# A change to a kernel

A Trainium2 kernel in Tile for eight cores. Each change is traced through the code before it is run; then its result is given, and at the end why.

## The inputs

From the reference program:

~~~python
kernel_name = 'mk_prb_d1_jaxref_r8_b5fa3d'
~~~

The reference program's inputs, by name, type and shape, before any split over the cores:

~~~text
L0_attn_x: bfloat16 [16, 256, 256]
L0_attn_gamma: bfloat16 [256]
L0_attn_beta: bfloat16 [256]
L0_attn_W1: bfloat16 [128, 256]
L0_attn_b1: bfloat16 [128]
L0_attn_W2: bfloat16 [64, 128]
L0_attn_b2: bfloat16 [64]
L0_attn_W3: bfloat16 [1, 64]
L0_attn_b3: bfloat16 [1]
L0_attn_Wqkv: bfloat16 [192, 256]
L0_attn_bqkv: bfloat16 [192]
L0_attn_Wout: bfloat16 [256, 64]
L0_attn_bout: bfloat16 [256]
L0_ffn_router: bfloat16 [256, 8]
L0_ffn_w_up_gate: bfloat16 [8, 256, 352]
L0_ffn_w_down: bfloat16 [8, 176, 256]
L0_ffn_shared_w_up_gate: bfloat16 [256, 1408]
L0_ffn_shared_w_down: bfloat16 [704, 256]
~~~

## The kernel

This version passes the check below.

~~~python
import concourse.bass as bass
from concourse import mybir
F32 = mybir.dt.float32
F16 = mybir.dt.float16
BF = mybir.dt.bfloat16
U16 = mybir.dt.uint16
ALU = mybir.AluOpType
AF = mybir.ActivationFunctionType
AX = mybir.AxisListType
EPS = 1e-5
CAP = 1280
NEG = -3.0e38
def input_shard_spec():
    return {"L0_attn_x": (("core_a", "core_b", "hbm"), None, None)}
def kernel(tc, ins, outs):
    nc = tc.nc
    V, S, G, T, Y = nc.vector, nc.scalar, nc.gpsimd, nc.tensor, nc.sync
    x = ins["L0_attn_x"]
    out = outs[0]
    groups = [list(range(8))]
    from contextlib import ExitStack
    es = ExitStack()
    C = es.enter_context(tc.sbuf_pool(name="const", bufs=1))
    W = es.enter_context(tc.sbuf_pool(name="work", bufs=2))
    PP = es.enter_context(tc.psum_pool(name="pp", bufs=2))
    PM = es.enter_context(tc.psum_pool(name="pm", bufs=3))
    PSM = es.enter_context(tc.psum_pool(name="psm", bufs=1))
    def col(name, n=128):
        return C.tile([n, 1], F32, name=name)
    xt = C.tile([128, 4, 256], BF, name="xt")
    xf = x[:, :, :].rearrange("b (h p) d -> p (b h) d", p=128)
    w1 = C.tile([128, 256], BF, name="w1")
    gb = C.tile([128, 2, 2], BF, name="gb")
    b1b = C.tile([128, 1], BF, name="b1b")
    b2b = C.tile([128, 1], BF, name="b2b")
    b3b = C.tile([128, 1], BF, name="b3b")
    w3b = C.tile([128, 1], BF, name="w3b")
    w2 = C.tile([64, 128], BF, name="w2")
    Y.dma_start(out=xt[:, 0, :], in_=xf[:, 0, :])
    S.dma_start(out=xt[:, 1, :], in_=xf[:, 1, :])
    Y.dma_start(out=w1[:], in_=ins["L0_attn_W1"][:, :])
    with nc.allow_non_contiguous_dma("tiny vectors"):
        S.dma_start(out=gb[:, 0, :], in_=ins["L0_attn_gamma"][:].rearrange("(a p) -> p a", p=128))
        Y.dma_start(out=b1b[:], in_=ins["L0_attn_b1"][:].unsqueeze(1))
        Y.dma_start(out=w2[:], in_=ins["L0_attn_W2"][:, :])
        S.dma_start(out=xt[:, 2:4, :], in_=xf[:, 2:4, :])
        for h in range(2):
            Y.dma_start(out=b2b[64 * h:64 * h + 64, :], in_=ins["L0_attn_b2"][:].unsqueeze(1))
        for h in range(2):
            Y.dma_start(out=w3b[64 * h:64 * h + 64, :], in_=ins["L0_attn_W3"][:, :].rearrange("a b -> b a"))
        Y.dma_start(out=b3b[:], in_=ins["L0_attn_b3"][:].partition_broadcast(128))
        Y.dma_start(out=gb[:, 1, :], in_=ins["L0_attn_beta"][:].rearrange("(a p) -> p a", p=128))
    rt = C.tile([128, 2, 8], BF, name="rt")
    Y.dma_start(out=rt[:], in_=ins["L0_ffn_router"][:, :].rearrange("(a p) e -> p a e", p=128))
    NF = 2112
    wg = C.tile([128, 2, NF], BF, name="wg")
    wu = C.tile([128, 2, NF], BF, name="wu")
    wd = C.tile([128, 17, 256], BF, name="wd")
    wug = ins["L0_ffn_w_up_gate"]
    sug = ins["L0_ffn_shared_w_up_gate"]
    for a in range(2):
        Y.dma_start(out=wg[:, a, 1408:NF], in_=sug[128 * a:128 * a + 128, 0:704])
        Y.dma_start(out=wu[:, a, 1408:NF], in_=sug[128 * a:128 * a + 128, 704:1408])
    wqkv = C.tile([64, 3, 256], BF, name="wqkv")
    Y.dma_start(out=wqkv[:], in_=ins["L0_attn_Wqkv"][:, :].rearrange("(t f) d -> f t d", f=64))
    bkv = C.tile([128, 3, 4], BF, name="bkv")
    with nc.allow_non_contiguous_dma("tiny vectors"):
        for g in range(8):
            Y.dma_start(
                out=bkv[16 * g:16 * g + 16, :, :],
                in_=ins["L0_attn_bqkv"][:].rearrange("(t s c) -> s t c", t=3, s=16))
    wo = C.tile([128, 2, 64], BF, name="wo")
    Y.dma_start(out=wo[:], in_=ins["L0_attn_Wout"][:, :].rearrange("(a p) k -> p a k", p=128))
    bo = C.tile([128, 256], BF, name="bo")
    Y.dma_start(out=bo[:], in_=ins["L0_attn_bout"][:].partition_broadcast(128))
    for a in range(2):
        Y.dma_start(out=wg[:, a, 0:1408].rearrange("p (e i) -> p e i", e=8),
                    in_=wug[:, 128 * a:128 * a + 128, 0:176].rearrange("e p i -> p e i"))
        Y.dma_start(out=wu[:, a, 0:1408].rearrange("p (e i) -> p e i", e=8),
                    in_=wug[:, 128 * a:128 * a + 128, 176:352].rearrange("e p i -> p e i"))
    Y.dma_start(out=wd[:, 0:11, :],
                in_=ins["L0_ffn_w_down"][:, :, :].rearrange("e i d -> (e i) d").rearrange("(t p) d -> p t d", p=128))
    Y.dma_start(out=wd[:, 11:16, :],
                in_=ins["L0_ffn_shared_w_down"][0:640, :].rearrange("(t p) d -> p t d", p=128))
    Y.dma_start(out=wd[0:64, 16, :], in_=ins["L0_ffn_shared_w_down"][640:704, :])
    PEe = mybir.EngineType.PE
    pe_order = ExitStack()
    pe_order.enter_context(tc.manual_schedule(engines={PEe}))
    setup = tc.manual_schedule(engines={mybir.EngineType.DVE, mybir.EngineType.Activation, mybir.EngineType.Pool})
    setup.__enter__()
    ones = C.tile([128, 128], F32, name="ones")
    V.memset(ones[:], 1.0)
    dum = C.tile([128, 1], F32, name="dum")
    S.activation(out=dum[:], in_=ones[:, 0:1], func=AF.Sqrt)
    idf = C.tile([128, 128], F32, name="idf")
    G.affine_select(out=idf[:], in_=ones[:], pattern=[[-1, 128]], compare_op=ALU.is_equal,
                    fill=0.0, base=0, channel_multiplier=1)
    idb = C.tile([128, 128], BF, name="idb")
    V.tensor_copy(out=idb[:], in_=idf[:])
    i2 = C.tile([128, 64], F16, name="i2")
    id16 = C.tile([128, 128], F16, name="id16")
    nid16 = C.tile([128, 128], F16, name="nid16")
    gmask = C.tile([128, 128], F16, name="gmask")
    ndiag = C.tile([128, 2, 256], F32, name="ndiag")
    one256 = W.tile([128, 256], F32, name="one256", tag="xh")
    onesb = C.tile([128, 128], BF, name="onesb")
    rtri = C.tile([128, 8, 8], F32, name="rtri")
    ltri = C.tile([128, 128], BF, name="ltri")
    wqz = C.tile([128, 2, 4, 240], F16, name="wqz")
    b3 = col("b3")
    V.tensor_copy(out=i2[0:64, :], in_=idf[0:64, 0:64])
    V.tensor_copy(out=i2[64:128, :], in_=idf[64:128, 64:128])
    V.tensor_copy(out=id16[:], in_=idf[:])
    V.tensor_scalar(out=nid16[:], in0=idf[:], scalar1=-1.0, scalar2=None, op0=ALU.mult)
    V.memset(one256[:], 1.0)
    V.memset(onesb[:], 1.0)
    gbf = C.tile([128, 2, 2], F32, name="gbf")
    G.tensor_copy(out=gbf[:, 0, :], in_=gb[:, 0, :])
    b1 = col("b1"); G.tensor_copy(out=b1[:], in_=b1b[:])
    b2 = col("b2"); G.tensor_copy(out=b2[:], in_=b2b[:])
    w3 = C.tile([128, 2], F16, name="w3")
    G.memset(w3[:], 0.0)
    G.tensor_copy(out=w3[0:64, 0:1], in_=w3b[0:64, :])
    G.tensor_copy(out=w3[64:128, 1:2], in_=w3b[64:128, :])
    for ih in range(2):
        G.affine_select(out=ndiag[:, ih, :], in_=one256[:], pattern=[[-1, 256]], compare_op=ALU.not_equal,
                        fill=0.0, base=128 * ih, channel_multiplier=1)
    gm1 = W.tile([128, 128], F32, name="gm1", tag="gm1", bufs=1)
    G.affine_select(out=gm1[:], in_=ones[:], pattern=[[-16, 8], [0, 16]], compare_op=ALU.is_ge,
                    fill=0.0, base=0, channel_multiplier=1)
    G.affine_select(out=gmask[:], in_=gm1[:], pattern=[[16, 8], [0, 16]], compare_op=ALU.is_ge,
                    fill=0.0, base=15, channel_multiplier=-1)
    G.affine_select(out=ltri[:], in_=ones[:], pattern=[[1, 128]], compare_op=ALU.is_gt,
                    fill=0.0, base=0, channel_multiplier=-1)
    G.affine_select(out=rtri[:].rearrange("p a b -> p (a b)"), in_=ones[:, 0:64], pattern=[[1, 8], [-1, 8]],
                    compare_op=ALU.is_gt, fill=0.0, base=0, channel_multiplier=0)
    pool_last = G.memset(wqz[:], 0.0)
    def mm(name, p=128, n=512, dt=F32):
        return PM.tile([p, n], dt, name=name, tag="mm")
    xht = C.tile([128, 2, 512], F32, name="xht")
    hneg = C.tile([128, 512], F32, name="hneg")
    hd = C.tile([128, 512, 2], F16, name="hd")
    u16 = C.tile([128, 512], F16, name="u16")
    c16 = C.tile([128, 512], F16, name="c16")
    mv = C.tile([128, 4, 2], F32, name="mv")
    rat = C.tile([128, 4], F32, name="rat")
    rp = C.tile([128, 2, 2, 2], F32, name="rp")
    sq = C.tile([128, 2, 2, 2], F32, name="sq")
    w1g = C.tile([128, 2, 128], F32, name="w1g")
    w2t = C.tile([128, 128], F16, name="w2t")
    w2n = C.tile([128, 64], F16, name="w2n")
    anchors = []
    def ln(b):
        st = W.tile([128, 2, 6], F32, name="st", tag="st")
        ve = W.tile([128, 2, 2], F32, name="ve", tag="ve")
        for v in range(2):
            u = 2 * b + v
            V.bn_stats(out=st[:, v, :], in_=xt[:, u, :])
            V.bn_aggr(out=mv[:, u, :], in_=st[:, v, :])
        m_ = mv[:, 2 * b:2 * b + 2, :]
        V.tensor_scalar(out=ve[:, :, 0:1], in0=m_[:, :, 1:2], scalar1=EPS, scalar2=None, op0=ALU.add)
        V.tensor_scalar(out=ve[:, :, 1:2], in0=m_[:, :, 1:2], scalar1=1.0 + EPS,
                        scalar2=EPS * EPS, op0=ALU.mult, op1=ALU.add)
        S.activation(out=sq[:, b], in_=ve[:], func=AF.Sqrt)
        V.reciprocal(out=rp[:, b], in_=sq[:, b])
        yield
        xh = W.tile([128, 2, 256], F32, name="xh", tag="xh")
        ps = mm(f"pxh{b}")
        for v in range(2):
            u = 2 * b + v
            V.tensor_scalar(out=xh[:, v, :], in0=xt[:, u, :], scalar1=mv[:, u, 0:1], scalar2=rp[:, b, v, 1:2],
                            op0=ALU.subtract, op1=ALU.mult)
            for a in range(2):
                T.transpose(out=ps[:, 256 * a + 128 * v:256 * a + 128 * v + 128],
                            in_=xh[:, v, 128 * a:128 * a + 128], identity=idf[:])
        yield
        bc = slice(256 * b, 256 * b + 256)
        V.tensor_copy(out=xht[:, 0, bc], in_=ps[:, 0:256])
        S.activation(out=xht[:, 1, bc], in_=ps[:, 256:512], func=AF.Copy)
        yield
        ps = mm(f"ph{b}", n=256)
        for a in range(2):
            T.matmul(out=ps[:], lhsT=w1g[:, a, :], rhs=xht[:, a, bc], start=(a == 0), stop=(a == 1))
        anchors.append(S.activation(out=u16[:, bc], in_=ps[:], func=AF.Identity, bias=b1[:], scale=1.0))
        anchors.append(V.tensor_scalar(out=hneg[:, bc], in0=ps[:], scalar1=-1.0, scalar2=None, op0=ALU.mult))
    def hid2(b):
        bc = slice(256 * b, 256 * b + 256)
        S.activation(out=hd[:, bc, :], in_=hneg[:, bc].unsqueeze(2).broadcast_to([128, 256, 2]), func=AF.Copy,
                     scale=-1.0)
        yield
        ps = mm(f"pc{b}", n=256)
        T.matmul(out=ps[:], lhsT=w2t[:], rhs=u16[:, bc], start=True, stop=True)
        S.activation(out=c16[:, bc], in_=ps[:], func=AF.Identity, bias=b2[:], scale=1.0)
        yield
        V.scalar_tensor_tensor(out=c16[64:128, bc], in0=ps[64:128, :], scalar=b2[64:128, :], in1=c16[64:128, bc],
                               op0=ALU.add, op1=ALU.subtract)
    g0 = ln(0)
    next(g0)
    ps = mm("pw1", dt=BF, n=1024)
    for a in range(2):
        T.transpose(out=ps[:, 128 * a:128 * a + 128], in_=w1[:, 128 * a:128 * a + 128], identity=idb[:])
    for a in range(2):
        S.activation(out=w1g[:, a, :], in_=ps[:, 128 * a:128 * a + 128], func=AF.Copy, scale=gbf[:, 0, a:a + 1])
    for _ in g0:
        pass
    ps = mm("pw2", dt=BF, n=1024)
    T.transpose(out=ps[:, 0:64], in_=w2[:], identity=idb[0:64, 0:64])
    S.activation(out=w2t[:].rearrange("p (a f) -> p a f", a=2),
                 in_=ps[:, 0:64].unsqueeze(1).broadcast_to([128, 2, 64]), func=AF.Copy)
    S.activation(out=w2n[:], in_=ps[:, 0:64], func=AF.Copy, scale=-1.0)
    for _ in hid2(0):
        pass
    setup.__exit__(None, None, None)
    for a_ in (anchors[0], anchors[1], pool_last):
        es.enter_context(tc.issue_after(getattr(a_, "ins", a_)))
    def rows_ts(b, j0, pat):
        pt = W.tile([128, 8, 256], F16, name="pt", tag="pt", bufs=6)
        bc = slice(256 * b, 256 * b + 256)
        for rr, e in enumerate(pat):
            j = 256 * b + j0 + rr
            if e == "A":
                S.activation(out=pt[:, rr, :], in_=u16[:, bc], func=AF.Relu, bias=hneg[:, j:j + 1], scale=1.0)
            else:
                (G if e == "P" else V).tensor_scalar(out=pt[:, rr, :], in0=u16[:, bc], scalar1=hneg[:, j:j + 1],
                                                     scalar2=0.0, op0=ALU.add, op1=ALU.max)
        return pt
    def rows_s(c0, n, j0, nj):
        pt = W.tile([128, nj, n], F16, name="pts", tag="pts", bufs=4)
        G.tensor_tensor(out=pt[:], in0=u16[:, c0:c0 + n].unsqueeze(1).broadcast_to([128, nj, n]),
                        in1=hd[:, j0:j0 + nj, 0:1].broadcast_to([128, nj, n]), op=ALU.subtract)
        return pt
    def rows_s2(pt):
        V.tensor_scalar(out=pt[:], in0=pt[:], scalar1=0.0, scalar2=None, op0=ALU.max)
        return pt
    def rows_tt(c0, n, j0, nj):
        pt = W.tile([128, nj, n], F16, name="pt", tag="pt", bufs=6)
        V.tensor_tensor(
            out=pt[:].rearrange("p j (i c) -> p j i c", c=2),
            in0=u16[:, c0:c0 + n].rearrange("p (i c) -> p i c", c=2).unsqueeze(1).broadcast_to([128, nj, n // 2, 2]),
            in1=hd[:, j0:j0 + nj, :].unsqueeze(2).broadcast_to([128, nj, n // 2, 2]), op=ALU.min)
        return pt
    def layer2(pt, n, c0=None):
        m = 512 // n
        pp = PP.tile([128, 1024], F32, name="pp", tag="pp")
        ptv = pt[:].rearrange("p (s t) i -> p t s i", t=2)
        if c0 is not None:
            for bk in range(2):
                for t in range(2):
                    T.matmul(out=pp[64 * t:64 * t + 64, 512 * bk:512 * bk + 512], lhsT=i2[:],
                             rhs=c16[:, c0:c0 + n].unsqueeze(1).broadcast_to([128, m, n]), start=True, stop=False)
        for bk in range(2):
            for t in range(2):
                T.matmul(out=pp[64 * t:64 * t + 64, 512 * bk:512 * bk + 512],
                         lhsT=w2t[:, 0:64] if c0 is None else w2n[:],
                         rhs=ptv[:, t, m * bk:m * bk + m, :], start=(c0 is None), stop=True)
        q = W.tile([128, 1024], F16, name="q", tag="q", bufs=5)
        if c0 is None:
            S.activation(out=q[:], in_=pp[:], func=AF.Relu, bias=b2[:], scale=1.0)
        else:
            S.activation(out=q[:], in_=pp[:], func=AF.Relu)
        return q
    def layer3(q, n, simp, j0, ih=0):
        for c in range(8):
            if n == 256:
                dst = simp[:, c % 2, j0 + 2 * (c // 2):j0 + 2 * (c // 2) + 2]
            else:
                dst = simp[:, ih, j0 + 2 * c:j0 + 2 * c + 2]
            T.matmul(out=dst, lhsT=q[:, 128 * c:128 * c + 128], rhs=w3[:], start=True, stop=True)
    base = C.tile([128, 4, 256], F32, name="base")
    xn0 = C.tile([128, 4, 256], BF, name="xn0")
    x0tb = C.tile([128, 2, 512], BF, name="x0tb")
    bcf = C.tile([128, 2, 4], F32, name="bcf")
    call = C.tile([128, 8, 8], F32, name="call")
    ee = C.tile([128, 4, 8], F32, name="ee")
    pos = C.tile([128, 4, 8], F32, name="pos")
    def x0():
        for u in range(4):
            V.tensor_scalar(out=xn0[:, u, :], in0=xt[:, u, :], scalar1=mv[:, u, 0:1],
                            scalar2=rp[:, u // 2, u % 2, 0:1], op0=ALU.subtract, op1=ALU.mult)
        rr = rp[:, :, :, 0:1].rearrange("p a b c -> p (a b c)")
        V.tensor_tensor(out=rat[:], in0=rr, in1=sq[:, :, :, 1:2].rearrange("p a b c -> p (a b c)"), op=ALU.mult)
        V.tensor_scalar(out=bcf[:, 0, :], in0=rr, scalar1=1.0, scalar2=None, op0=ALU.add)
        V.scalar_tensor_tensor(out=bcf[:, 1, :], in0=mv[:, :, 0], scalar=-1.0, in1=rr, op0=ALU.mult, op1=ALU.mult)
        V.tensor_copy(out=b3[:], in_=b3b[:])
        yield
        ps = mm("px0", dt=BF, n=1024)
        for a in range(2):
            for u in range(4):
                o = 512 * a + 128 * u
                T.transpose(out=ps[:, o:o + 128], in_=xn0[:, u, 128 * a:128 * a + 128], identity=idb[:])
        for a in range(2):
            S.activation(out=x0tb[:, a, :], in_=ps[:, 512 * a:512 * a + 512], func=AF.Copy)
    def base0():
        for u in range(4):
            G.tensor_scalar(out=base[:, u, :], in0=xt[:, u, :], scalar1=bcf[:, 0, u:u + 1],
                            scalar2=bcf[:, 1, u:u + 1], op0=ALU.mult, op1=ALU.add)
            yield
    cbp = C.tile([128, 11, 512], BF, name="cbp")
    cbd = nc.dram_tensor("cbd", [8, 512], BF)
    def router():
        rtf = C.tile([128, 2, 8], F32, name="rtf")
        V.tensor_copy(out=rtf[:], in_=rt[:])
        lg = C.tile([128, 4, 8], F32, name="lg")
        ps = mm("plg")
        for u in range(4):
            for a in range(2):
                T.matmul(out=ps[:, 8 * u:8 * u + 8], lhsT=xht[:, a, 128 * u:128 * u + 128], rhs=rtf[:, a, :],
                         start=(a == 0), stop=(a == 1))
        for u in range(4):
            V.tensor_scalar(out=lg[:, u, :], in0=ps[:, 8 * u:8 * u + 8], scalar1=rat[:, u:u + 1], scalar2=None,
                            op0=ALU.mult)
        top = C.tile([128, 4, 8], F32, name="top")
        rep = C.tile([128, 4, 8], F32, name="rep")
        for u in range(4):
            V.max(out=top[:, u, :], in_=lg[:, u, :])
        vfix = C.tile([128, 4, 8], F32, name="vfix")
        V.memset(vfix[:], NEG)
        V.tensor_copy(out=vfix[:, :, 0:2], in_=top[:, :, 0:2])
        for u in range(4):
            V.match_replace(out=rep[:, u, :], in_to_replace=vfix[:, u, :], in_values=lg[:, u, :], imm_value=NEG)
        sel01 = C.tile([128, 4, 8], F32, name="sel01")
        V.tensor_tensor(out=sel01[:], in0=rep[:], in1=lg[:], op=ALU.not_equal)
        selb = C.tile([128, 4, 8], BF, name="selb")
        V.tensor_copy(out=selb[:], in_=sel01[:])
        le = C.tile([128, 4, 8], F32, name="le")
        es_ = C.tile([128, 4], F32, name="es_")
        V.tensor_tensor(out=es_[:], in0=top[:, :, 0], in1=top[:, :, 1], op=ALU.add)
        V.scalar_tensor_tensor(out=le[:], in0=es_[:].unsqueeze(2).broadcast_to([128, 4, 8]), scalar=-0.5, in1=lg[:],
                               op0=ALU.mult, op1=ALU.add)
        S.activation(out=ee[:], in_=le[:], func=AF.Tanh)
        V.tensor_scalar(out=ee[:], in0=ee[:], scalar1=1.0, scalar2=0.5, op0=ALU.add, op1=ALU.mult)
        V.tensor_tensor(out=ee[:], in0=ee[:], in1=sel01[:], op=ALU.mult)
        yield
        yield
        ps = mm("ppos")
        for u in range(4):
            T.matmul(out=ps[:, 8 * u:8 * u + 8], lhsT=ltri[:], rhs=selb[:, u, :], start=True, stop=(u == 0))
            for k in range(u):
                T.matmul(out=ps[:, 8 * u:8 * u + 8], lhsT=onesb[:], rhs=selb[:, k, :], start=False, stop=(k == u - 1))
        for k in range(4):
            T.matmul(out=ps[:, 32:40], lhsT=onesb[:], rhs=selb[:, k, :], start=(k == 0), stop=(k == 3))
        V.tensor_copy(out=pos[:].rearrange("p u e -> p (u e)"), in_=ps[:, 0:32])
        cmine = C.tile([128, 8], F32, name="cmine")
        V.tensor_copy(out=cmine[:], in_=ps[:, 32:40])
        with tc.collective(replica_groups=groups, shared_outs=[call[:]], sems=1) as cc:
            (rs,) = cc.sems
            cc.remote_dma_broadcast_einops(call[:], cmine[:], remote_sem=rs, repeat="R p f -> S p R f")
            cc.wait_inc(rs, 16, acquire=[call[:]])
    def comb():
        pid = nc.vector.partition_id()
        cm = C.tile([128, 8, 8], F32, name="cm")
        V.tensor_tensor(out=cm[:], in0=call[:],
                        in1=rtri[:, bass.ds(pid, 1), :].rearrange("p a r -> p (a r)").unsqueeze(2).broadcast_to([128, 8, 8]),
                        op=ALU.mult)
        cb = C.tile([128, 8], F32, name="cb")
        V.tensor_reduce(out=cb[:], in_=cm[:].rearrange("p r e -> p e r"), axis=AX.X, op=ALU.add)
        V.tensor_tensor(out=pos[:], in0=pos[:], in1=cb[:].unsqueeze(1).broadcast_to([128, 4, 8]), op=ALU.add)
        V.scalar_tensor_tensor(out=ee[:], in0=pos[:], scalar=float(CAP), in1=ee[:], op0=ALU.is_lt, op1=ALU.mult)
        cbt = C.tile([8, 512], BF, name="cbt")
        yield
        ps = mm("pct", p=8)
        for u in range(4):
            T.transpose(out=ps[:, 128 * u:128 * u + 128], in_=ee[:, u, :], identity=idf[:])
        V.tensor_copy(out=cbt[:], in_=ps[:])
        yield
        Y.dma_start(out=cbd[:, :], in_=cbt[:])
        for e in range(8):
            lo = 176 * e
            while lo < 176 * e + 176:
                ft, p = lo // 128, lo % 128
                n = min(128 - p, 176 * e + 176 - lo)
                Y.dma_start(out=cbp[p:p + n, ft, :], in_=cbd[e, :].partition_broadcast(n))
                lo += n
    xnt16 = C.tile([128, 2, 512], F16, name="xnt16")
    bkvf = C.tile([128, 3, 4], F32, name="bkvf")
    wkr = C.tile([128, 2, 2, 4, 128], F16, name="wkr")
    kvt = C.tile([128, 2, 256, 8], F16, name="kvt")
    qq = C.tile([128, 4, 16, 4], F16, name="qq")
    wox = C.tile([128, 2, 4, 128], BF, name="wox")
    wor = C.tile([128, 4, 256], BF, name="wor")
    def tables_w():
        V.tensor_copy(out=gbf[:, 1, :], in_=gb[:, 1, :])
        V.tensor_copy(out=bkvf[:], in_=bkv[:])
        V.tensor_scalar(out=bkvf[:, 0, :], in0=bkvf[:, 0, :], scalar1=2.0 ** -0.5, scalar2=None, op0=ALU.mult)
        for a in range(2):
            S.activation(out=xnt16[:, a, :], in_=xht[:, a, :], func=AF.Identity, bias=gbf[:, 1, a:a + 1],
                         scale=gbf[:, 0, a:a + 1])
        yield
        ps = mm("pwq", dt=BF, n=1024)
        for t in range(3):
            for a in range(2):
                o = (t * 2 + a) * 64
                T.transpose(out=ps[:, o:o + 64], in_=wqkv[:, t, 128 * a:128 * a + 128], identity=idb[0:64, 0:64])
        for a in range(2):
            V.tensor_scalar(out=wqz[:, a, :, 112:128], in0=ps[:, 64 * a:64 * a + 64].rearrange("p (s c) -> p c s", c=4),
                            scalar1=2.0 ** -0.5, scalar2=None, op0=ALU.mult)
            for t in range(2):
                o = (t * 2 + 2 + a) * 64
                S.activation(out=wkr[:, t, a].rearrange("p c (g s) -> p c g s", g=8),
                             in_=ps[:, o:o + 64].rearrange("p (s c) -> p c s", c=4).unsqueeze(2).broadcast_to([128, 4, 8, 16]),
                             func=AF.Copy)
    def tables_kv():
        for t in range(2):
            for cd in range(4):
                h2, d = cd // 2, cd % 2
                e = t * 4 + d * 2 + h2
                if cd % 2 == 0:
                    yield
                ps = mm(f"pkv{e}")
                for a in range(2):
                    T.matmul(out=ps[:], lhsT=wkr[:, t, a, cd, :], rhs=xnt16[:, a, :],
                             start=(a == 0), stop=(a == 1))
                S.activation(out=kvt[:, :, :, e].rearrange("p b j -> p (b j)"), in_=ps[:], func=AF.Identity,
                             bias=bkvf[:, 1 + t, cd:cd + 1], scale=1.0)
    def tables_q():
        ps = mm("pq")
        for cd in range(4):
            if cd % 2 == 0:
                yield
            for g in range(8):
                for a in range(2):
                    T.matmul(out=ps[:, 64 * cd:64 * cd + 64], lhsT=wqz[:, a, cd, 112 - 16 * g:240 - 16 * g],
                             rhs=xnt16[:, a, :].rearrange("p (u g r) -> p g u r", u=4, g=8)[:, g],
                             start=(g == 0 and a == 0), stop=(g == 7 and a == 1))
        yield
        for cd in range(4):
            e = (cd % 2) * 2 + cd // 2
            S.activation(out=qq[:, :, :, e], in_=ps[:, 64 * cd:64 * cd + 64].rearrange("p (u r) -> p u r", u=4),
                         func=AF.Identity, bias=bkvf[:, 0, cd:cd + 1], scale=1.0)
    def tables_o():
        for a in range(2):
            G.tensor_copy(out=wox[:, a].rearrange("p c (g s) -> p c g s", g=8),
                          in_=wo[:, a, :].rearrange("p (s c) -> p c s", c=4).unsqueeze(2).broadcast_to([128, 4, 8, 16]))
        for cd in range(4):
            if cd % 2 == 0:
                yield
            ps = mm(f"pwo{cd}", n=256)
            for a in range(2):
                T.matmul(out=ps[:, 128 * a:128 * a + 128], lhsT=wox[:, a, cd, :], rhs=idb[:],
                         start=True, stop=True)
            d, h2 = cd % 2, cd // 2
            S.activation(out=wor[:, d * 2 + h2, :], in_=ps[:, 0:256], func=AF.Copy)
    h2t = C.tile([128, 17, 512], BF, name="h2t")
    def ffn(ft, tail=False):
        n = 128 if ft < 16 else 64
        pg = mm("pg", p=n)
        pu = mm("pu", p=n)
        for ps_, w_ in ((pg, wg), (pu, wu)):
            for a in range(2):
                T.matmul(out=ps_[:], lhsT=w_[:, a, 128 * ft:128 * ft + n], rhs=x0tb[:, a, :],
                         start=(a == 0), stop=(a == 1))
        sg = W.tile([n, 512], BF, name="sg", tag="sg")
        S.activation(out=sg[:], in_=pg[:], func=AF.Silu)
        yield
        if ft < 11:
            hh = W.tile([n, 512], BF, name="hh", tag="hh")
            V.tensor_tensor(out=hh[:], in0=sg[:], in1=pu[:], op=ALU.mult)
            V.tensor_tensor(out=h2t[0:n, ft, :], in0=hh[:], in1=cbp[:, ft, :], op=ALU.mult)
        else:
            V.tensor_tensor(out=h2t[0:n, ft, :], in0=sg[:], in1=pu[:], op=ALU.mult)
    def ffn_down(u):
        ps = mm("pdn", n=256)
        for ft in range(17):
            n = 128 if ft < 16 else 64
            T.matmul(out=ps[:], lhsT=h2t[0:n, ft, 128 * u:128 * u + 128], rhs=wd[0:n, ft, :],
                     start=(ft == 0), stop=False)
            if ft == 8:
                yield
        T.matmul(out=ps[:], lhsT=onesb[0:1, :], rhs=bo[0:1, :], start=False, stop=True)
        finish(u, ps)
    ot = C.tile([128, 4, 256], BF, name="ot")
    seen = set()
    seen_done = set()
    ov = out[:, :, :].rearrange("(r c) (h p) d -> p r (c h) d", c=2, p=128)
    def finish(u, ps):
        if u not in seen:
            seen.add(u)
            V.tensor_tensor(out=base[:, u, :], in0=base[:, u, :], in1=ps[:], op=ALU.add)
            return
        V.tensor_tensor(out=ot[:, u, :], in0=base[:, u, :], in1=ps[:], op=ALU.add)
        if u >= 2:
            lo = u
        elif seen_done.update([u]) is None and len(seen_done) == 2:
            lo, u = 0, 1
        else:
            return
        w = u + 1 - lo
        oa = W.tile([128, 8, w, 256], BF, name="oa", tag=("oa", "pts", "pt")[u - 1], bufs=(1, 4, 6)[u - 1])
        with tc.collective(replica_groups=groups, shared_outs=[oa[:]], sems=1) as cc:
            (rs,) = cc.sems
            cc.remote_dma_broadcast_einops(oa[:], ot[:, lo:u + 1, :], remote_sem=rs, repeat="R p c f -> S p R c f")
            cc.wait_inc(rs, 16, acquire=[oa[:]])
        for k in range(w):
            (Y if k % 2 else S).dma_start(out=ov[:, :, lo + k, :], in_=oa[:, :, k, :])
    def topk(u, simp):
        sim = W.tile([128, 256], F32, name="sim", tag="sim")
        V.scalar_tensor_tensor(out=sim[:], in0=simp[:, u % 2, :], scalar=b3[:], in1=ndiag[:, u % 2, :], op0=ALU.add,
                               op1=ALU.mult)
        m8 = W.tile([128, 32], F32, name="m8", tag="m8")
        ix = W.tile([128, 32], U16, name="ix", tag="ix")
        ix4 = W.tile([128, 32], U16, name="ix4", tag="ix4")
        gt = W.tile([128, 400, 4], F32, name="gt", tag="gt")
        data = kvt[:, u // 2, :, :].bitcast(F32)
        for r in range(4):
            c = slice(8 * r, 8 * r + 8)
            V.max(out=m8[:, c], in_=sim[:])
            V.max_index(out=ix[:, c], in_max=m8[:, c], in_values=sim[:])
            if r < 3:
                V.match_replace(out=sim[:], in_to_replace=m8[:, c], in_values=sim[:], imm_value=NEG)
            if r == 1:
                V.tensor_scalar(out=ix4[:, 0:16], in0=ix[:, 0:16], scalar1=4.0, scalar2=None, op0=ALU.mult)
                G.indirect_copy(out=gt[:, 0:224, :], data=data, idxs=ix4[:, 0:14], i_know_this_is_slow=True)
        V.tensor_scalar(out=ix4[:, 16:26], in0=ix[:, 16:26], scalar1=4.0, scalar2=None, op0=ALU.mult)
        G.indirect_copy(out=gt[:, 224:400, :], data=data, idxs=ix4[:, 14:25], i_know_this_is_slow=True)
        return gt
    def attn(u, gt):
        gv = gt[:].bitcast(F16)
        t1 = W.tile([128, 25, 16, 4], F16, name="t1", tag="t1", bufs=1)
        g4 = gv.rearrange("p (t r) e -> p t r e", r=16)
        halves = ((0, 14), (14, 25))
        for lo, hi in halves:
            V.tensor_tensor(out=t1[:, lo:hi], in0=g4[:, lo:hi, :, 0:4],
                            in1=qq[:, u, :, :].unsqueeze(1).broadcast_to([128, hi - lo, 16, 4]), op=ALU.mult)
        t1v = t1[:].rearrange("p t r e -> p (t r) e")
        yield
        pss = []
        for lo, hi in halves:
            ps = mm("psc", n=448)
            cols = slice(16 * lo, 16 * hi)
            n = 32 * (hi - lo)
            T.matmul(out=ps[:, 0:n], lhsT=id16[:], rhs=t1v[:, cols, 0:2], start=True, stop=False)
            T.matmul(out=ps[:, 0:n], lhsT=id16[:], rhs=t1v[:, cols, 2:4], start=False, stop=True)
            pss.append(ps)
        mx = W.tile([128, 3, 32], F16, name="mx", tag="mx")
        for h, (lo, hi) in enumerate(halves):
            V.tensor_reduce(out=mx[:, h, :], in_=pss[h][:, 0:32 * (hi - lo)].rearrange("p (t c) -> p c t", c=32),
                            axis=AX.X, op=ALU.max)
        V.tensor_tensor(out=mx[:, 2, :], in0=mx[:, 0, :], in1=mx[:, 1, :], op=ALU.max)
        t2 = W.tile([128, 400, 6], F16, name="t2", tag="t2", bufs=1)
        yield
        for h, (lo, hi) in enumerate(halves):
            n = 32 * (hi - lo)
            cols = slice(16 * lo, 16 * hi)
            T.matmul(out=pss[h][:, 0:n], lhsT=id16[:], rhs=t1v[:, cols, 0:2], start=True, stop=False)
            T.matmul(out=pss[h][:, 0:n], lhsT=id16[:], rhs=t1v[:, cols, 2:4], start=False, stop=False)
            T.matmul(out=pss[h][:, 0:n], lhsT=nid16[:], rhs=mx[:, 2:3, :].broadcast_to([128, hi - lo, 32]),
                     start=False, stop=True)
            S.activation(out=t2[:, 16 * lo:16 * hi, 4:6], in_=pss[h][:, 0:n].rearrange("p (n h) -> p n h", h=2),
                         func=AF.Exp)
            V.tensor_tensor(out=t2[:, 16 * lo:16 * hi, 0:4].rearrange("p n (d h) -> p n d h", d=2),
                            in0=gv[:, 16 * lo:16 * hi, 4:8].rearrange("p n (d h) -> p n d h", d=2),
                            in1=t2[:, 16 * lo:16 * hi, 4:6].unsqueeze(2).broadcast_to([128, 16 * (hi - lo), 2, 2]),
                            op=ALU.mult)
        yield
        tv = t2[:].rearrange("p (t r) e -> p t (r e)", r=16)
        pac = mm("pac", n=96)
        for k in range(25):
            T.matmul(out=pac[:], lhsT=id16[:], rhs=tv[:, k, :], start=(k == 0), stop=(k == 24))
        acc = pac[:].rearrange("p (r e) -> p r e", e=6)
        rl = W.tile([128, 16, 2], F32, name="rl", tag="rl")
        V.reciprocal(out=rl[:], in_=acc[:, :, 4:6])
        ao = W.tile([128, 4, 16], BF, name="ao", tag="ao")
        V.tensor_tensor(out=ao[:].rearrange("p (d h) r -> p r d h", d=2),
                        in0=acc[:, :, 0:4].rearrange("p r (d h) -> p r d h", d=2),
                        in1=rl[:].unsqueeze(2).broadcast_to([128, 16, 2, 2]), op=ALU.mult)
        ax = W.tile([128, 4, 8, 16], BF, name="ax", tag="ax")
        V.tensor_tensor(out=ax[:], in0=ao[:].unsqueeze(2).broadcast_to([128, 4, 8, 16]),
                        in1=gmask[:].rearrange("p (g r) -> p g r", r=16).unsqueeze(1).broadcast_to([128, 4, 8, 16]),
                        op=ALU.mult)
        yield
        ps = mm("pao", n=256)
        for cd in range(4):
            T.matmul(out=ps[:], lhsT=ax[:, cd].rearrange("p g r -> p (g r)"), rhs=wor[:, cd, :],
                     start=(cd == 0), stop=(cd == 3))
        finish(u, ps)
    bg = {}
    def at(n, f, *a):
        bg.setdefault(n, []).append((f, a))
    def ts(b, k, pat):
        return (lambda: rows_ts(b, 8 * k, pat), 256, None, b, 8 * k, 0)
    def sub(b, k):
        return (None, 256, None, b, 8 * k, 0)
    def sub16(u, j0):
        return (None, 128, None, u // 2, j0, u % 2)
    def tt(b, k):
        return (lambda: rows_tt(256 * b, 256, 256 * b + 8 * k, 8), 256, 256 * b, b, 8 * k, 0)
    def tt16(u, j0):
        return (lambda: rows_tt(128 * u, 128, 256 * (u // 2) + j0, 16), 128, 128 * u, u // 2, j0, u % 2)
    plan = [ts(0, 0, "DADDDADD"), tt(0, 1), tt(0, 2)]
    for k in range(3, 32):
        plan.append((tt(0, k), sub(0, k), ts(0, k, "DDADDDDD" if k < 12 else "DDDDDDDD"))[k % 3])
    for k in range(8):
        plan += [sub(1, 2 * k), ts(1, 2 * k + 1, "DDDDDDDD"),
                 (sub16 if k % 2 else tt16)(2, 128 + 16 * k)]
    for k in range(8):
        plan.append((sub16 if k % 2 else tt16)(3, 128 + 16 * k))
    N = len(plan)
    U2 = N - 9
    at(5, ln, 1)
    at(11, x0)
    at(13, router)
    at(15, hid2, 1)
    at(17, tables_w)
    at(21, tables_kv)
    at(23, comb)
    at(27, tables_q)
    at(31, tables_o)
    at(43, base0)
    for ft, n in zip([11, 12, 13, 14, 15, 16] + list(range(11)),
                     [15, 17, 19, 21, 25, 27, 29, 31, 33, 35, 37, 39, 41, 43, 45, 47, 49]):
        at(n, ffn, ft)
    at(53, lambda: at_attn(0))
    at(57, lambda: at_attn(1))
    at(51, ffn_down, 0)
    at(55, ffn_down, 1)
    at(63, lambda: at_attn(2))
    gts = {}
    def tk(u, simp):
        with (tc.high_priority() if u > 2 else ExitStack()):
            gts[u] = topk(u, simp)
    def at_attn(u):
        yield from attn(u, gts[u])
    simps = {}
    def do_w3(n, q):
        _, nn, c0, b, j0, ih = plan[n]
        if b not in simps:
            simps[b] = PSM.tile([128, 2, 256], F32, name="simp", tag="simp")
        layer3(q, nn, simps[b], j0, ih)
        if n == 31:
            tk(0, simps[0])
            tk(1, simps[0])
        if n == U2:
            tk(2, simps[1])
    def step(gens, prio):
        left = []
        with tc.high_priority(offset=max(0, tc.cur_priority - prio)):
            for g in gens:
                try:
                    next(g)
                    left.append(g)
                except StopIteration:
                    pass
        return left
    live = []
    snap = []
    AHEAD, LATE = 4, 2
    subs = [n for n in range(N) if plan[n][0] is None]
    pts, raw, qs = {}, {}, {}
    def start_subs(k):
        while subs and (len(raw) < 4 or subs[0] <= k):
            n = subs.pop(0)
            _, nn, c0, b, j0, ih = plan[n]
            raw[n] = rows_s(256 * b + 128 * ih, nn, 256 * b + j0, 2048 // nn)
    for n in range(min(AHEAD, N)):
        if plan[n][0] is not None:
            pts[n] = plan[n][0]()
    start_subs(0)
    for n in range(N):
        snap.append(tc.cur_priority)
        m = n + AHEAD
        if m < N and plan[m][0] is not None:
            pts[m] = plan[m][0]()
        m = n + LATE
        if m in raw:
            pts[m] = rows_s2(raw.pop(m))
        qs[n] = layer2(pts.pop(n), plan[n][1], plan[n][2])
        start_subs(n)
        if n % 2:
            for m in (n - 3, n - 2):
                if m >= 0:
                    do_w3(m, qs.pop(m))
            live += [f(*a) for f, a in bg.get(n, [])]
            live = step(live, snap[max(0, n - 2)])
    do_w3(N - 2, qs.pop(N - 2))
    do_w3(N - 1, qs.pop(N - 1))
    tk(3, simps[1])
    a2, a3 = live[-1], at_attn(3)
    for g in live[:-1]:
        for _ in g:
            pass
    downs = [ffn_down(u) for u in (2, 3)]
    def run(g):
        for _ in g:
            pass
    next(a2)
    next(downs[0])
    next(a2)
    run(downs[0])
    next(a2)
    next(downs[1])
    run(a2)
    next(a3)
    next(a3)
    next(a3)
    run(downs[1])
    run(a3)
    pe_order.close()
    es.close()
~~~

## The check

Each version is built for the chip and then run in the instruction-level simulator with its race detector on. The run must end, and the outputs must be finite and agree with the reference within bounds. A version can fail by a data race, a semaphore race, a deadlock, NaN or inf, wrong values, a read of memory that it has not written, or a refusal by the build. The simulator fills memory that was never written with NaN and refuses most reads of bytes that still belong to an earlier tile. Tile gives a tile its slot at its first write; tiles of one tag take their slots in the order in which the code first writes them, while other ready work may be reordered; a deadlock over slots is found when the kernel is built.

## Change 1, to the kernel above

~~~diff
--- before.py
+++ after.py
@@ -90,6 +90,8 @@
     setup.__enter__()
     ones = C.tile([128, 128], F32, name="ones")
     V.memset(ones[:], 1.0)
+    wrm = C.tile([128, 512], BF, name="wrm")
+    V.memset(wrm[:], 0.0)
     dum = C.tile([128, 1], F32, name="dum")
     S.activation(out=dum[:], in_=ones[:, 0:1], func=AF.Sqrt)
     idf = C.tile([128, 128], F32, name="idf")
@@ -135,6 +137,10 @@
     G.affine_select(out=rtri[:].rearrange("p a b -> p (a b)"), in_=ones[:, 0:64], pattern=[[1, 8], [-1, 8]],
                     compare_op=ALU.is_gt, fill=0.0, base=0, channel_multiplier=0)
     pool_last = G.memset(wqz[:], 0.0)
+    def warm(k):
+        ps = PP.tile([128, 1024], F32, name="pwarm", tag="pp")
+        for _ in range(k):
+            T.matmul(out=ps[:, 0:512], lhsT=wrm[:, 0:128], rhs=wrm[:], start=True, stop=True)
     def mm(name, p=128, n=512, dt=F32):
         return PM.tile([p, n], dt, name=name, tag="mm")
     xht = C.tile([128, 2, 512], F32, name="xht")
@@ -195,12 +201,17 @@
         V.scalar_tensor_tensor(out=c16[64:128, bc], in0=ps[64:128, :], scalar=b2[64:128, :], in1=c16[64:128, bc],
                                op0=ALU.add, op1=ALU.subtract)
     g0 = ln(0)
+    warm(5)
     next(g0)
     ps = mm("pw1", dt=BF, n=1024)
     for a in range(2):
         T.transpose(out=ps[:, 128 * a:128 * a + 128], in_=w1[:, 128 * a:128 * a + 128], identity=idb[:])
     for a in range(2):
         S.activation(out=w1g[:, a, :], in_=ps[:, 128 * a:128 * a + 128], func=AF.Copy, scale=gbf[:, 0, a:a + 1])
+    warm(3)
+    next(g0)
+    warm(1)
+    next(g0)
     for _ in g0:
         pass
     ps = mm("pw2", dt=BF, n=1024)
@@ -306,6 +317,8 @@
             for a in range(2):
                 T.matmul(out=ps[:, 8 * u:8 * u + 8], lhsT=xht[:, a, 128 * u:128 * u + 128], rhs=rtf[:, a, :],
                          start=(a == 0), stop=(a == 1))
+            if u == 1:
+                yield
         for u in range(4):
             V.tensor_scalar(out=lg[:, u, :], in0=ps[:, 8 * u:8 * u + 8], scalar1=rat[:, u:u + 1], scalar2=None,
                             op0=ALU.mult)
@@ -493,8 +506,8 @@
         for k in range(w):
             (Y if k % 2 else S).dma_start(out=ov[:, :, lo + k, :], in_=oa[:, :, k, :])
     def topk(u, simp):
-        sim = W.tile([128, 256], F32, name="sim", tag="sim")
-        V.scalar_tensor_tensor(out=sim[:], in0=simp[:, u % 2, :], scalar=b3[:], in1=ndiag[:, u % 2, :], op0=ALU.add,
+        sims = [W.tile([128, 256], F32, name=f"sim{r}", tag=f"sim{r}", bufs=1 + (r < 1)) for r in range(4)]
+        V.scalar_tensor_tensor(out=sims[0][:], in0=simp[:, u % 2, :], scalar=b3[:], in1=ndiag[:, u % 2, :], op0=ALU.add,
                                op1=ALU.mult)
         m8 = W.tile([128, 32], F32, name="m8", tag="m8")
         ix = W.tile([128, 32], U16, name="ix", tag="ix")
@@ -503,10 +516,10 @@
         data = kvt[:, u // 2, :, :].bitcast(F32)
         for r in range(4):
             c = slice(8 * r, 8 * r + 8)
-            V.max(out=m8[:, c], in_=sim[:])
-            V.max_index(out=ix[:, c], in_max=m8[:, c], in_values=sim[:])
+            V.max(out=m8[:, c], in_=sims[r][:])
             if r < 3:
-                V.match_replace(out=sim[:], in_to_replace=m8[:, c], in_values=sim[:], imm_value=NEG)
+                V.match_replace(out=sims[r + 1][:], in_to_replace=m8[:, c], in_values=sims[r][:], imm_value=NEG)
+            V.max_index(out=ix[:, c], in_max=m8[:, c], in_values=sims[r][:])
             if r == 1:
                 V.tensor_scalar(out=ix4[:, 0:16], in0=ix[:, 0:16], scalar1=4.0, scalar2=None, op0=ALU.mult)
                 G.indirect_copy(out=gt[:, 0:224, :], data=data, idxs=ix4[:, 0:14], i_know_this_is_slow=True)
@@ -525,7 +538,7 @@
         yield
         pss = []
         for lo, hi in halves:
-            ps = mm("psc", n=448)
+            ps = mm("psc", n=448) if u < 3 else PP.tile([128, 1024], F32, name="psc", tag="pp")
             cols = slice(16 * lo, 16 * hi)
             n = 32 * (hi - lo)
             T.matmul(out=ps[:, 0:n], lhsT=id16[:], rhs=t1v[:, cols, 0:2], start=True, stop=False)
@@ -609,10 +622,10 @@
     for ft, n in zip([11, 12, 13, 14, 15, 16] + list(range(11)),
                      [15, 17, 19, 21, 25, 27, 29, 31, 33, 35, 37, 39, 41, 43, 45, 47, 49]):
         at(n, ffn, ft)
-    at(53, lambda: at_attn(0))
-    at(57, lambda: at_attn(1))
-    at(51, ffn_down, 0)
-    at(55, ffn_down, 1)
+    at(45, lambda: at_attn(0))
+    at(49, lambda: at_attn(1))
+    at(53, ffn_down, 0)
+    at(57, ffn_down, 1)
     at(63, lambda: at_attn(2))
     gts = {}
     def tk(u, simp):
@@ -687,10 +700,9 @@
     next(a2)
     run(downs[0])
     next(a2)
-    next(downs[1])
-    run(a2)
     next(a3)
     next(a3)
+    run(a2)
     next(a3)
     run(downs[1])
     run(a3)
~~~

### Trace

1. The hunks, in order.
   - `wrm` [128,512] BF in C, with a DVE memset.
   - `warm(k)`: a tile of tag `pp`, k matmuls into columns 0:512.
   - `warm(5)`, `warm(3)` and `warm(1)` are placed around the steps of `g0`.
   - The router gains a yield after u == 1, with `plg` half filled.
   - topk: one `sim` becomes `sim0`..`sim3` (bufs 2,1,1,1), and `max_index` moves after `match_replace`.
   - attn(3) takes `psc` from PP.
   - attn 0/1 start at 45/49, ffn_down 0/1 at 53/57.
   - The tail reorders a2, a3 and `downs[1]`.

2. Warm-up. `V.memset(wrm[:], 0.0)` writes all 512 columns. It precedes every warm matmul in the code, and Tile orders the read after it. lhsT [128,128] and rhs [128,512], both bf16, give 512 fp32 columns, which is one 2 KiB bank. The tile is never read, so its release waits for PE writes only. Three calls on two slots: the third reuses a slot whose matmuls come earlier in the same manual PE order. Could the bits these matmuls leave disturb `layer2`? Each of its groups begins with `start=True` on its own bank and quadrants, and the Trainium skill's PSUM page says this clears the bits there before overwriting. The zeros do not survive.

3. Steps of `g0`. `ln` has three yields, so four segments. `next(g0)` runs the statistics; `pw1` and `w1g` follow. The next two calls run the transposes and the copies to `xht`, and the `for` runs the `w1g` matmul. `w1g` is still written before it is read, and the segment order is as before.

4. Router. Segments now run at n = 13, 15, 17, 19. `plg` is held from 13 to 15. At 15 the router stands ahead of the new hid2(1) and ffn(11) in `live`, so its last matmuls issue first. The groups are sequential per u, each finished before the next `start`; old data remains although bits clear. `call` is traced at 19, and comb reads it at 23. `rat` comes from x0's first segment at 11. No order is lost.

5. topk. Is each tile written before it is read? `sims[0]` comes from the scalar_tensor_tensor; `sims[r+1]` comes from `match_replace` in round r, for r = 0, 1, 2; round 3 reads `sims[3]`. `max_index` reads `sims[r]`, which is no longer modified, so it finds the same indices as before. At r == 1, `ix[:, 0:16]` is complete, since `max_index` precedes the `ix4` line. With one buffer for sim1..3, tk(1) waits for tk(0)'s DVE readers, none of which depends on tk(1).

6. Space grows by 1024 (`wrm`) + 3072 (sims) = 4096 bytes per partition, so a sum is needed, with 32-byte padding.
   - C, large ones: wg+wu 16896, wd 8704, h2t 17408, cbp 11264, kvt 8192, xht 4096, base 4096, wkr 4096, wqz 3840. With all the rest C comes to 112480.
   - W: pt 24576, pts 16384, gt 12800, q 10240, oa 8192, t2 4800, xh 4096, sg+hh 4096, t1 3200, sim 2048, ax 2048, others 2112, giving 94592.
   - Before 207072, after 211168. The Trainium skill's SBUF page gives 224 − 16, about 208 KiB. About 1,700 bytes remain; the margin is thin, but the sum fits.

   PSUM is unchanged: PP 2×2 banks, PM 3, PSM 1, in all 8.

7. Attention moved earlier. N = 32 + 24 + 8 = 64. gts[0] and gts[1] are made at n = 33. `qq` is complete at 33, `wor` at 35, `kvt` at 29. attn(0) runs 45, 47, 49, 51, 53; attn(1) 49..57. `base0` writes u = 0..3 at 43..49, before the first `finish(0)` at 53. ffn(10) ends at 51, and ffn_down(0) reads all of `h2t` from 53. `seen` accepts either order of attn and ffn_down, so `ot` gets the same three terms; u = 0 and 1 are both done at 59, and one broadcast goes out.

8. PM slots under manual PE order. At n = 47 attn(0) takes two `psc` tiles, which need PE again at 49. Then ffn(9) needs `pg` and `pu`, with one slot left. Does `pu` wait for ever? `pg` takes the third slot; its only reader is `S.activation(out=sg[:], in_=pg[:], ...)`, on ACT, which is outside manual scheduling and needs no later PE work. After it `pg` is released and `pu` may take that slot.

   That needs allocation from free slots rather than strict rotation. The old tail shows it: there `pac`, `pdn` of downs[1] and `pao` were followed by attn(3)'s two `psc`, with `pdn` held until later PE work. Rotation would have blocked the second `psc` on `pdn`; the kernel passed, so a free slot serves.

   `sg` has two slots, and the older ones are freed by DVE. At 49 attn(0) stands before ffn(10), so its rewrite of `psc` goes first.

9. Later trips. At 51: `pac`, then attn(1)'s two `psc`. At 53: `pao` takes the slot freed by `pac`, attn(1) finishes with its `psc`, then ffn_down(0) takes `pdn`. At 55 `pac` beside `pdn`; at 57 `pao`, then ffn_down(1). Each fits three slots. `t1` (bufs=1): attn(1) writes at 49 after attn(0)'s last reads in the same step. `t2`: read at 51, rewritten at 53. gt2 at 57 takes attn(0)'s slot, already read.

10. Tail. At n = 63 `live` is only a2, at its first yield, so `live[-1]` is right. Then: a2 `psc`×2, downs[0] `pdn`, a2 rewrite, downs[0] ends, a2 `pac`. a3 writes `t1` (a2's reads are past) and takes two PP tiles; all layer2 tiles were issued and need only ACT to free. Then a2's `pao`, and a3's third segment writes `t2`, read already by a2's `pac`. downs[1] runs in full, then a3 ends. a3's `psc` uses at most 448 columns of a 1024-wide tile, inside the first bank, and only slices `0:n` are read. finish(2) precedes finish(3) on all cores alike.

11. Weighing. No unwritten read, lost wait or PE slot cycle was found. The riskiest new access is `pu` at n = 47 with two `psc` held; the Silu read of `pg` closes it. The second risk is the SBUF margin of about 1,700 bytes, where an unseen builder reserve could matter. The forecast is a pass.

Verdict before the run: it passes the check (chance of passing: 85 in 100).

### Result

The version passed the check.

## Why change 1 passed

A near version deadlocked:

~~~text
concourse.bass_interp.DeadlockException: Deadlock detected!
Tile pao_2442 (needed by I-2443, InstMatmult from kernel.py::586) is waiting for a slot of tag 'mm' of pool 'pm' (bufs=3); all of that tag's slots are held by pdn_2421, psc_2431, psc_2434.
If the tiles on a line above must be live at the same time, raise bufs= for their tag or give some of them another tag.
Core 0, ins I-2444, InstMatmult from kernel.py::586 deadlocked waiting for instruction I-2443, InstMatmult from kernel.py::586 to start in instruction I-2444
Core 0, ins I-2445, InstMatmult from kernel.py::586 deadlocked waiting for instruction I-2444, InstMatmult from kernel.py::586 to start in instruction I-2445
[cut]
~~~

From that version to this one:

~~~diff
--- before.py
+++ after.py
@@ -539,5 +539,5 @@
         pss = []
         for lo, hi in halves:
-            ps = mm("psc", n=448)
+            ps = mm("psc", n=448) if u < 3 else PP.tile([128, 1024], F32, name="psc", tag="pp")
             cols = slice(16 * lo, 16 * hi)
             n = 32 * (hi - lo)
@@ -702,5 +702,4 @@
     next(a2)
     next(a3)
-    next(downs[1])
     next(a3)
     run(a2)
~~~

The plan could break most easily in the tail, at the three `mm` slots. The PE order is manual, and a tile takes its slot at its first write.

The near version ran `next(a3)`, `next(downs[1])`, `next(a3)`, `run(a2)` with all `psc` from `mm`. When `run(a2)` reached `pao`, `pdn` and two `psc` held every slot. `pdn` still needed the later `run(downs[1])`. The `psc` pair needed the rewrite in attn(3)'s third segment. Both were PE work behind `pao`, which is the message: `pao_2442` waits, slots "held by pdn_2421, psc_2431, psc_2434".

Here `PP.tile([128, 1024], F32, name="psc", tag="pp")` takes attn(3)'s pair out of `mm`, and `downs[1]` first runs after `run(a2)`. At `pao` no `mm` slot is held by work that still needs the PE; the last `pac` needs only DVE. Recounted, either edit alone seems to suffice: `pdn` plus `pao` is two slots, two `psc` plus `pao` is three (not run).

The starting kernel was protected by `run(a2)` before the first `next(a3)`.

The rule, from the code and the message: with the PE order manual, a tile whose first write is PE work and is blocked on its slot stops all later PE work, so at least one holder must be able to release without any of it (at n = 47 `pg` does, although both `psc` need later PE work). The build found the near fault, so nothing reached a chip.

The trace in hindsight. The forecast was right. Step 10 decided it: attn(3) "takes two PP tiles", then a2's `pao`, then `downs[1]` in full. It does not say that four live `mm` tiles would have blocked there. Step 11 ranks `pu` at n = 47 as riskiest, while the near run shows the tail as the tight place.

The recount agrees: 112480 + 94592 = 207072, plus 4096 is 211168, leaving about 1,700 of about 208 KiB; N = 64; router segments at 13, 15, 17, 19.

The result settles the step 11 doubt about a builder reserve, and the step 8 inference that a free slot serves in place of strict rotation, which the old tail already supported.

To carry over. When generators on a manually ordered PE queue are re-interleaved, list at each first write by the PE the tiles of that tag still live, and, where they fill every slot, check that at least one holder needs no PE work placed later. Moving one generator's tiles to another pool, or delaying one holder, changes that count.
